# A change to a kernel

A Trainium2 kernel in raw Bass. Each change is traced through the code before it is run; then its result is given, and at the end why.

## The inputs

From the reference program:

~~~python
kernel_name = 'mk_gnn_resnorm_d2_gnn_r64_1a8d89'
~~~

The reference program's inputs, by name, type and shape:

~~~text
x: float32 [50000, 128]
src: int32 [25000]
dst: int32 [25000]
edge_attr_128: float32 [25000, 128]
L0_gnn_W1: float32 [256, 256]
L0_gnn_b1: float32 [256]
L0_gnn_W2: float32 [256, 128]
L0_gnn_b2: float32 [128]
L1_gnn_qkv_w: float32 [384, 128]
L1_gnn_qkv_b: float32 [384]
L1_gnn_out_w: float32 [128, 128]
L1_gnn_out_b: float32 [128]
~~~

## The kernel

This version passes the check below. Parts that the changes do not touch are left out, as marked.

~~~python
from contextlib import ExitStack
import concourse.bass as bass
from concourse import mybir
F32 = mybir.dt.float32
BF16 = mybir.dt.bfloat16
I32 = mybir.dt.int32
ALU = mybir.AluOpType
ACT = mybir.ActivationFunctionType
P = 128
NODES = 50000
EDGES = 25000
TILES = 4
GROUP = TILES * P
NG = -(-NODES // GROUP)
EG = -(-EDGES // GROUP)
EPAD = EG * GROUP
ET = EPAD // P
EROW = EPAD // P
HID = 256
HEADS = 8
HD = P // HEADS
EPS = 1e-5
FAR = 1.0e30
PAD_NODE = NODES
SKIP = 65536.0
ZROWS = -(-NODES // (EG * P))
ZSTEP = P * ZROWS
def build(nc, x, attr, dst_tile, next_tile, src_tile, dst_row, prev_row, first_dst, last_dst, w1, b1, w2, b2, qkv_wT, qkv_b, out_wT,
          out_b, ident_c, head_sum_c, out):
    table_d = nc.dram_tensor("table_scratch", (NODES, P), F32).ap()
    same_d = nc.dram_tensor("same_scratch", (EPAD,), BF16).ap()
    reset_d = nc.dram_tensor("reset_scratch", (EPAD,), BF16).ap()
    rcount_d = nc.dram_tensor("rcount_scratch", (EPAD,), F32).ap()
    bias_d = nc.dram_tensor("bias_scratch", (6, P), BF16).ap()
    ctx = ExitStack()
    with ctx:
        def sb(name, shape, dt=F32):
            return ctx.enter_context(nc.sbuf_tensor(name, shape, dt))
        def sem(name):
            return ctx.enter_context(nc.semaphore(name))
        ident = sb("ident", [P, P])
        head_sum = sb("head_sum", [P, P])
        w1_sb = sb("w1_sb", [P, 2, HID])
        w2_sb = sb("w2_sb", [P, 2, P])
        qkvw_sb = sb("qkvw_sb", [P, 3 * P])
        outw_sb = sb("outw_sb", [P, P])
        b1_sb = sb("b1_sb", [P, 2])
        qkvb_sb = sb("qkvb_sb", [P, 3])
        outb_bc = sb("outb_bc", [P, P])
        bias_row = sb("bias_row", [1, 2, P])
# ... lines 51 to 53 left out
        ones3 = sb("ones3", [3, P], BF16)
        one1 = sb("one1", [1, 1])
        eps = sb("eps", [P, 1])
        zeros = sb("zeros", [P, 4 * P])
        src_i = sb("src_i", [P, ET], I32)
        scatter_i = sb("scatter_i", [P, ET], I32)
        gather_i = sb("gather_i", [P, ET], I32)
        rcount_t = sb("rcount_t", [P, ET])
        start_row = sb("start_row", [1, P + 1])
        start_in = sb("start_in", [P, 1])
        needs = sb("needs", [P, 3])
        needs_i = sb("needs_i", [1, 3 * P], I32)
# ... lines 66 to 68 left out
        rows = sb("rows", [P, EG, TILES, P])
        attr_sb = sb("attr_sb", [P, 4, TILES, P])
        attr_tail = sb("attr_tail", [P, TILES, P])
        same_sb = sb("same_sb", [P, 4, GROUP], BF16)
        sumT = sb("sumT", [P, 4, GROUP])
        xn = sb("xn", [P, 4, TILES, P])
        an = sb("an", [P, 4, TILES, P])
# ... lines 76 to 89 left out
        def lend(tensor, n, cols, dt=F32, parts=P):
            flat = tensor[:, :, :, :].rearrange("p a b c -> p (a b c)")[0:parts, n * EROW:n * EROW + cols]
            return flat if dt == F32 else flat.bitcast(dt)
# ... lines 93 to 96 left out
        rcount_r = lend(x1, 0, EROW)
        dst_i, next_i = lend(x1, 1, EROW, I32), lend(x1, 2, EROW, I32)
        dst_f, next_f, inner_f, scatter_f = (lend(x1, n, EROW) for n in (3, 4, 5, 6))
        first_i, first_f, first_c = lend(x1, 7, EG, I32, NG), lend(x1, 8, EG, parts=NG), lend(x1, 9, EG, parts=NG)
        edge_end_i, edge_end = lend(o2, 0, 1, I32), lend(o2, 1, 1)
        last_i, last_f = lend(o2, 2, 1, I32, EG), lend(o2, 3, 1, parts=EG)
        base_i, base_f, base_c = lend(o2, 4, NG, I32, EG), lend(o2, 5, NG, parts=EG), lend(o2, 6, NG, parts=EG)
        zbase_i, zbase_f, zbase_c = lend(o2, 7, EG, I32, EG), lend(o2, 8, EG, parts=EG), lend(o2, 9, EG, parts=EG)
        same_bf = sb("same_bf", [P, EROW], BF16)
        reset_bf = sb("reset_bf", [P, EROW], BF16)
        rcount_l = xn[0:ET // 2, 0, 0:2, :]
        src_idx = sb("src_idx", [P, 4, TILES], I32)
        out_idx = sb("out_idx", [P, 4, TILES], I32)
        xs = attr_sb
        reset_sb = same_sb
        xsT, xdT = xT, aT
        qT, keep = hT[:, 0, 0, :], hT[:, 0, 1, :]
        qk = hT[:, 1, :, :]
# ... lines 115 to 121 left out
        rden = sb("rden", [P, TILES, HEADS])
        z3, o3 = xn, an
        xd = sb("xd", [P, 2, GROUP])
        st3 = sb("st3", [P, TILES, 6])
        mv3 = sb("mv3", [P, 4, TILES, 2])
        sd3 = sb("sd3", [P, 4, TILES])
        rs3 = sb("rs3", [P, 4, TILES])
        nb3 = sb("nb3", [P, 4, TILES])
        banks = [ctx.enter_context(nc.psum_tensor(f"bank{i}", [P, GROUP], F32)) for i in range(8)]
        names = """weights_in rows_in tiles_in attr_tail_in zeroed gate_act bias_out bias_in masks_out rcount_out rcount_in
            consts_set zeros_set iota_done gate_sp gate_dve setup_v setup_t setup_c gate
            a_T a_scan a_back a_mean
            n_T n_evac n_h n_relu n_y n_z n_stats n_aggr n_sd n_rs n_x1 n_z2 n_stats2 n_aggr2 n_sd2 n_rs2 n_nb2 n_out needs_made
            e_idx e_idx2 e_xd e_T e_evac e_q e_k e_v e_qT e_vT e_qk e_s e_mx e_keep e_drop e_rise e_decay e_prob e_pv e_den e_acc
            e_back e_rden e_attn e_attnT e_attnTs e_o e_z e_stats e_aggr e_sd e_rs e_nb e_out e_carry scattered stored needs_in""".split()
        s = {n: sem(n) for n in names}
        attr_in = [sem(f"attr_in{k}") for k in range(4)]
        zero_out = [sem(f"zero_out{k}") for k in range(4)]
        dst_in = [sem(f"dst_in{k}") for k in range(4)]
        same_in = [sem(f"same_in{k}") for k in range(4)]
        mean_out = [sem(f"mean_out{k}") for k in range(4)]
# ... lines 143 to 147 left out
        o3_out = [sem(f"o3_out{k}") for k in range(4)]
        def steps(eng, total, lag, body, begin=0):
            first = -(-(4 + lag) // 4) * 4
            last = (total - 1) // 4 * 4
            for g in range(begin, first):
                body(g, g % 4, g // 4)
            with eng.Fori(first // 4, last // 4) as i:
                for k in range(4):
                    body(i * 4 + k, k, i)
            for g in range(last, total + lag):
                body(g, g % 4, g // 4)
        def inside(g, total):
            return not isinstance(g, int) or 0 <= g < total
        def wait(eng, semaphore, value):
            if not isinstance(value, int) or value > 0:
                eng.wait_ge(semaphore, value)
        def slot_count(g, k, per, back=0):
            if isinstance(g, int):
                return ((g - k) // 4 + 1 - back) * per
            return (g - k) * (per // 4) + (1 - back) * per
        def node_base(g):
            return min(g * GROUP, NODES - GROUP) if isinstance(g, int) else g * GROUP
        def node_rows(t, g):
            return t[bass.ds(node_base(g), GROUP), :].rearrange("(p j) f -> p j f", j=TILES)
        def stand(eng, gate):
            eng.sem_inc(s[gate], 1)
        def all_uses(semaphores, total, per):
            return [(semaphores[k], slot_count((total - 1 - k) // 4 * 4 + k, k, per)) for k in range(4)]
        block = ctx.enter_context(nc.Block())
        @block.sync
        def _(sp):
            for t, src in ((cur_r, dst_row), (prev_r, prev_row)):
                sp.dma_start(t, src).then_inc(s["rows_in"], 16)
            for t, src in ((dst_i, dst_tile), (next_i, next_tile), (src_i[:, :], src_tile)):
                sp.dma_start(t, src).then_inc(s["tiles_in"], 16)
            sp.dma_start(first_i, first_dst.to_broadcast((NG, EG))).then_inc(s["needs_in"], 16)
            sp.dma_start(last_i, last_dst).then_inc(s["needs_in"], 16)
            for t, src in (
                (ident[:, :], ident_c), (head_sum[:, :], head_sum_c),
                (w1_sb[:, :, :], w1.rearrange("(c p) h -> p c h", p=P)),
                (w2_sb[:, :, :], w2.rearrange("(c p) h -> p c h", p=P)),
                (qkvw_sb[:, :], qkv_wT), (outw_sb[:, :], out_wT), (b1_sb[:, :], b1), (qkvb_sb[:, :], qkv_b),
                (outb_bc[:, :], out_b.to_broadcast((P, P))),
                (bias_row[:, 0, :], b2), (bias_row[:, 1, :], out_b),
            ):
                sp.dma_start(t, src).then_inc(s["weights_in"], 16)
            sp.wait_ge(s["zeros_set"], 2)
            full = (EDGES - (EG - 1) * GROUP) // P
            rest = EDGES - (EG - 1) * GROUP - full * P
            tail = attr[(EG - 1) * GROUP:, :]
            sp.dma_start(attr_tail[:, 0:full, :], tail[0:full * P, :].rearrange("(j p) f -> p j f", p=P))\
                .then_inc(s["attr_tail_in"], 16)
            sp.dma_start(attr_tail[0:rest, full, :], tail[full * P:full * P + rest, :])\
                .then_inc(s["attr_tail_in"], 16)
            sp.wait_ge(s["setup_v"], 9)
            sp.dma_start(same_d.rearrange("(p c) -> p c", p=P), same_bf[:, :]).then_inc(s["masks_out"], 16)
            sp.dma_start(reset_d.rearrange("(p c) -> p c", p=P), reset_bf[:, :]).then_inc(s["masks_out"], 16)
            sp.wait_ge(s["setup_v"], 14)
            sp.dma_start(rcount_d.rearrange("(p c) -> p c", p=P), rcount_r).then_inc(s["rcount_out"], 16)
            sp.wait_ge(s["rcount_out"], 16)
            sp.dma_start(rcount_l, rcount_d.rearrange("(b t p) -> t b p", b=2, p=P))\
                .then_inc(s["rcount_in"], 16)
            sp.wait_ge(s["setup_c"], 5)
            sp.dma_start(bias_d.rearrange("(a k) f -> a k f", a=1),
                         bias_part[:, :, :, :].rearrange("a k b f -> a (k b) f")).then_inc(s["bias_out"], 16)
            sp.wait_ge(s["bias_out"], 16)
            sp.dma_start(bias3[:, :, :], bias_d.rearrange("(k b) f -> k b f", b=2)).then_inc(s["bias_in"], 16)
            sp.wait_ge(s["masks_out"], 32)
            def edge_load(g, k, _=None):
                if not isinstance(g, int) or g < EG - 1:
                    wait(sp, s["a_T"], g - 3)
                    stand(sp, "gate_sp")
                    sp.dma_start(attr_sb[:, k, :, :],
                                 attr[bass.ds(g * GROUP, GROUP), :].rearrange("(j p) f -> p j f", p=P))\
                        .then_inc(attr_in[k], 16)
                if inside(g, EG):
                    wait(sp, s["a_scan"], g - 3)
                    stand(sp, "gate_sp")
                    sp.dma_start(same_sb[:, k, :],
                                 same_d[bass.ds(g * GROUP, GROUP)].unsqueeze(0).to_broadcast((P, GROUP)))\
                        .then_inc(same_in[k], 16)
            steps(sp, EG, 0, edge_load)
            sp.wait_ge(s["a_scan"], EG)
            def reset_load(g, k, _=None):
                if inside(g, EG):
                    wait(sp, s["e_keep"], g - 3)
                    stand(sp, "gate_sp")
                    sp.dma_start(reset_sb[:, k, :],
                                 reset_d[bass.ds(g * GROUP, GROUP)].unsqueeze(0).to_broadcast((P, GROUP)))\
                        .then_inc(reset_in[k], 16)
            for g in range(4):
                reset_load(g, g)
            sp.wait_ge(s["needs_made"], 1)
            def node_io(g, k, _=None):
                if inside(g, NG):
# ... lines 243 to 245 left out
                    stand(sp, "gate_sp")
                    sp.dma_start(xn[:, k, :, :], node_rows(x, g)).then_inc(node_in[k], 16)
                    sp.wait_ge(s["scattered"], need)
                    stand(sp, "gate_sp")
                    sp.dma_start(an[:, k, :, :], node_rows(table_d, g)).then_inc(node_in[k], 16)
                h, m = g - 5, (k - 5) % 4
                if inside(h, NG):
# ... lines 253 to 255 left out
                    if isinstance(h, int) and h == NG - 1:
                        sp.wait_ge(x1_out[(m - 1) % 4], slot_count(h - 1, (m - 1) % 4, 16))
                    stand(sp, "gate_sp")
                    sp.dma_start(node_rows(table_d, h), x1[:, m, :, :]).then_inc(x1_out[m], 16)
                h, m = g - 7, (k - 7) % 4
                if inside(h, NG):
                    sp.wait_ge(x1_out[m], slot_count(h, m, 16))
                    sp.sem_inc(s["stored"], 1)
                h, m = g - 8, k
                if inside(h, NG):
                    sp.wait_ge(s["n_out"], h + 1)
                    if isinstance(h, int) and h == NG - 1:
                        sp.wait_ge(o2_out[(m - 1) % 4], slot_count(h - 1, (m - 1) % 4, 16))
                    stand(sp, "gate_sp")
                    sp.dma_start(node_rows(out, h), o2[:, m, :, :]).then_inc(o2_out[m], 16)
# ... lines 271 to 273 left out
        def _(pool):
            nc.gpsimd.iota(edge_no_i, pattern=[[1, EROW]], base=0, channel_multiplier=EROW)\
                .then_inc(s["iota_done"], 1)
            nc.gpsimd.iota(edge_end_i, pattern=[[0, 1]], base=GROUP, channel_multiplier=GROUP)\
                .then_inc(s["iota_done"], 1)
            nc.gpsimd.iota(base_i, pattern=[[GROUP, NG]], base=0, channel_multiplier=0).then_inc(s["iota_done"], 1)
            nc.gpsimd.iota(zbase_i, pattern=[[ZSTEP, EG]], base=0, channel_multiplier=0).then_inc(s["iota_done"], 1)
            def scatter(target, index, source, done):
                for j in range(TILES):
                    pool.indirect_dma_start(
                        out=target, out_offset=bass.IndirectOffsetOnAxis(ap=index[:, j:j + 1], axis=0),
                        in_=source(j), in_offset=None, bounds_check=NODES - 1, oob_is_err=False,
                    ).then_inc(done, 16)
            def gather(source, index, target, done):
                for j in range(TILES):
                    pool.indirect_dma_start(
                        out=target(j), out_offset=None, in_=source,
                        in_offset=bass.IndirectOffsetOnAxis(ap=index[:, j:j + 1], axis=0),
                        bounds_check=NODES - 1, oob_is_err=False,
                    ).then_inc(done, 16)
            pool.wait_ge(s["setup_v"], 20)
            pool.wait_ge(s["needs_made"], 1)
            for g in range(EG + 2):
                k, m = g % 4, (g - 2) % 4
                if g < EG:
                    pool.wait_ge(s["a_mean"], g + 1)
                    pool.wait_ge(s["zeroed"], pool.value_load(need_zeroed[:, g:g + 1], min_val=1, max_val=EG))
                    stand(pool, "gate")
                    scatter(table_d, scatter_i[:, g * TILES:(g + 1) * TILES], lambda j: rows[:, g, j, :], mean_out[k])
                if g >= 2:
                    pool.wait_ge(mean_out[m], slot_count(g - 2, m, 64))
                    pool.sem_inc(s["scattered"], 1)
            for g in range(EG):
                pool.wait_ge(s["stored"], pool.value_load(need_stored[:, g:g + 1], min_val=1, max_val=NG))
                wait(pool, dst_in[g % 4], slot_count(g, g % 4, 64, 1))
                stand(pool, "gate")
                gather(table_d, gather_i[:, g * TILES:(g + 1) * TILES], lambda j: rows[:, g, j, :], dst_in[g % 4])
            for semaphore, count in all_uses(x1_out, NG, 16):
                pool.wait_ge(semaphore, count)
            stand(pool, "gate")
            def layer1_rows(g, k, _=None):
                if inside(g, EG):
                    wait(pool, s["e_T"], g - 3)
                    wait(pool, gathered[k], slot_count(g, k, 64, 1))
                    stand(pool, "gate")
                    nc.gpsimd.tensor_copy(src_idx[:, k, :], src_i[:, bass.ds(g * TILES, TILES)])\
                        .then_inc(s["e_idx"], 1)
                    pool.wait_ge(s["e_idx"], g + 1)
                    stand(pool, "gate")
                    gather(table_d, src_idx[:, k, :], lambda j: xs[:, k, j, :], gathered[k])
                h = g - 12
                if inside(h, EG):
                    if isinstance(h, int) and h == 0:
                        for semaphore, count in all_uses(o2_out, NG, 16):
                            pool.wait_ge(semaphore, count)
                    wait(pool, o3_out[k], slot_count(h, k, 64, 1))
                    stand(pool, "gate")
                    nc.gpsimd.tensor_copy(out_idx[:, k, :], scatter_i[:, bass.ds(h * TILES, TILES)])\
                        .then_inc(s["e_idx2"], 1)
                    pool.wait_ge(s["e_idx2"], h + 1)
                    pool.wait_ge(s["e_out"], h + 1)
                    stand(pool, "gate")
                    scatter(out, out_idx[:, k, :], lambda j: o3[:, k, j, :], o3_out[k])
            steps(pool, EG, 12, layer1_rows)
            for semaphore, count in all_uses(o3_out, EG, 64):
                pool.wait_ge(semaphore, count)
        @block.scalar
        def _(act):
            act.wait_ge(s["zeros_set"], 1)
            def zero_fill(g, k, _=None):
                if inside(g, EG):
                    if isinstance(g, int) and g == EG - 1:
                        act.wait_ge(zero_out[(k - 1) % 4], slot_count(g - 1, (k - 1) % 4, 16))
                    base = min(g * ZSTEP, NODES - ZSTEP) if isinstance(g, int) else g * ZSTEP
                    act.dma_start(table_d[bass.ds(base, ZSTEP), :].rearrange("(p a b) f -> p a (b f)", p=P, b=4),
                                  zeros[:, :].unsqueeze(1).to_broadcast((P, ZROWS // 4, 4 * P)))\
                        .then_inc(zero_out[k], 16)
                h, m = g - 3, (k - 3) % 4
                if inside(h, EG):
                    act.wait_ge(zero_out[m], slot_count(h, m, 16))
                    act.sem_inc(s["zeroed"], 1)
            steps(act, EG, 3, zero_fill)
            def node_act(g, k, _=None):
                if inside(g, NG):
                    act.wait_ge(s["n_T"], g + 1)
                    wait(act, s["n_h"], g - 1)
                    nc.scalar.activation(xT[:, k % 2, :], banks[0][:, :], ACT.Copy)
                    nc.scalar.activation(aT[:, k % 2, :], banks[1][:, :], ACT.Copy).then_inc(s["n_evac"], 1)
                h, m = g - 1, (k - 1) % 4
                if inside(h, NG):
                    act.wait_ge(s["n_h"], h + 1)
                    wait(act, s["n_y"], h - 1)
                    for c in range(2):
                        i = nc.scalar.activation(hT[:, m % 2, c, :], banks[2 + 2 * (m % 2) + c][:, :], ACT.Relu,
                                                 bias=b1_sb[:, c:c + 1])
                    i.then_inc(s["n_relu"], 1)
                h, m = g - 3, (k - 3) % 4
                if inside(h, NG):
                    act.wait_ge(s["n_aggr"], h + 1)
                    nc.scalar.activation(sd1[:, m, :], mv1[:, m, :, 1], ACT.Sqrt, bias=eps[:, :])\
                        .then_inc(s["n_sd"], 1)
                h, m = g - 5, (k - 5) % 4
                if inside(h, NG):
                    act.wait_ge(s["n_aggr2"], h + 1)
                    nc.scalar.activation(sd2[:, m, :], mv2[:, m, :, 1], ACT.Sqrt, bias=eps[:, :])\
                        .then_inc(s["n_sd2"], 1)
                h, m = g - 6, (k - 6) % 4
                if inside(h, NG):
                    act.wait_ge(s["n_nb2"], h + 1)
                    for j in range(TILES):
                        i = nc.scalar.activation(o2[:, m, j, :], o2[:, m, j, :], ACT.Identity,
                                                 bias=nb2[:, m, j:j + 1], scale=rs2[:, m, j:j + 1])
                    i.then_inc(s["n_out"], 1)
# ... lines 387 to 392 left out
            def row_copy(h, m):
                if inside(h, EG):
                    act.wait_ge(dst_in[m], slot_count(h, m, 64))
                    wait(act, s["e_T"], h - 1)
                    nc.scalar.activation(xd[:, m % 2, :],
                                         rows[:, bass.ds(h, 1), :, :].rearrange("p g j f -> p (g j f)"), ACT.Copy)\
                        .then_inc(s["e_xd"], 1)
            row_copy(0, 0)
            def edge_act(g, k, q):
# ... lines 402 to 407 left out
                if inside(g, EG):
                    act.wait_ge(s["e_T"], g + 1)
                    wait(act, s["e_v"], g - 1)
                    nc.scalar.activation(xsT[:, k % 2, :], banks[0][:, :], ACT.Copy)
                    nc.scalar.activation(xdT[:, k % 2, :], banks[1][:, :], ACT.Copy).then_inc(s["e_evac"], 1)
                h, m = g - 1, (k - 1) % 4
                if inside(h, EG):
# ... lines 415 to 423 left out
                if inside(h, EG):
                    act.wait_ge(s["e_attnT"], h + 1)
                    wait(act, s["e_o"], h)
                    nc.scalar.activation(attnT, banks[6][:, :], ACT.Copy).then_inc(s["e_attnTs"], 1)
                h, m = g - 8, k
                if inside(h, EG):
# ... lines 430 to 445 left out
        def _(dve):
            V = nc.vector
            done = [0, 0]
            def then(ins):
                done[0] += 1
                ins.then_inc(s["setup_v"], 1)
                dve.wait_ge(s["setup_v"], done[0])
            def thenc(ins):
                done[1] += 1
                ins.then_inc(s["setup_c"], 1)
                dve.wait_ge(s["setup_c"], done[1])
            V.memset(zeros[:, :], 0.0).then_inc(s["zeros_set"], 1)
            V.memset(attr_tail[:, :, :], 0.0).then_inc(s["zeros_set"], 1)
            V.memset(ones3[:, :], 1.0)
# ... lines 460 to 462 left out
            V.memset(eps[:, :], EPS).then_inc(s["consts_set"], 1)
            dve.wait_ge(s["rows_in"], 32)
            dve.wait_ge(s["iota_done"], 4)
            dve.wait_ge(s["consts_set"], 1)
# ... lines 467 to 482 left out
            then(V.reciprocal(rcount_r, count_r))
            dve.wait_ge(s["tiles_in"], 48)
            then(V.tensor_copy(dst_f, dst_i))
            then(V.tensor_copy(next_f, next_i))
# ... lines 487 to 489 left out
            then(V.tensor_scalar(gather_i[:, :], dst_f, float(NODES - 1), None, ALU.min))
            dve.wait_ge(s["needs_in"], 32)
            then(V.memset(needs[:, :], 1.0))
            then(V.tensor_copy(first_f, first_i))
# ... lines 494 to 499 left out
            then(V.tensor_scalar(base_c, base_f, last_f, None, ALU.is_le, ALU.add, accum_out=needs[0:EG, 1:2]))
            then(V.tensor_scalar(zbase_c, zbase_f, last_f, None, ALU.is_le, ALU.add, accum_out=needs[0:EG, 2:3]))
            dve.wait_ge(s["setup_t"], 3)
            V.tensor_scalar(needs_i[:, :], banks[5][0:1, 0:3 * P], 1.0, None, ALU.max).then_inc(s["needs_made"], 1)
            dve.wait_ge(s["weights_in"], 16 * 11)
            thenc(V.tensor_copy(bias_part[:, 0, :, :], bias_row[:, :, :]))
            thenc(V.tensor_tensor(bias_left[:, 0, :, :], bias_row[:, :, :], bias_part[:, 0, :, :], ALU.subtract))
            thenc(V.tensor_copy(bias_part[:, 1, :, :], bias_left[:, 0, :, :]))
            thenc(V.tensor_tensor(bias_left[:, 1, :, :], bias_left[:, 0, :, :], bias_part[:, 1, :, :], ALU.subtract))
            thenc(V.tensor_copy(bias_part[:, 2, :, :], bias_left[:, 1, :, :]))
            dve.wait_ge(s["setup_t"], 5)
            for b in range(2):
                V.tensor_copy(rcount_t[:, b * (ET // 2):(b + 1) * (ET // 2)], banks[4 + b][:, 0:ET // 2])\
                    .then_inc(s["setup_c"], 1)
            def sums(g, k, _=None):
                if inside(g, EG):
                    dve.wait_ge(s["a_T"], g + 1)
                    dve.wait_ge(same_in[k], slot_count(g, k, 16))
                    wait(dve, s["a_back"], g - 3)
                    wait(dve, s["a_scan"], g)
                    start = 0.0 if isinstance(g, int) and g == 0 else sumT[:, (k - 1) % 4, GROUP - 1:GROUP]
                    V.tensor_tensor_scan(sumT[:, k, :], same_sb[:, k, :], banks[k % 2][:, :], start,
                                         ALU.mult, ALU.add).then_inc(s["a_scan"], 1)
                h, m = g - 1, (k - 1) % 4
                if inside(h, EG):
                    dve.wait_ge(s["a_back"], h + 1)
                    for j in range(TILES):
                        i = V.tensor_scalar(rows[:, bass.ds(h, 1), j, :].rearrange("p g f -> p (g f)"),
                                            banks[2 + m % 2][:, j * P:(j + 1) * P],
                                            rcount_t[:, bass.ds(h * TILES + j, 1)], None, ALU.mult)
                    i.then_inc(s["a_mean"], 1)
            steps(dve, EG, 1, sums)
            def norm_stats(z, stats, mv, stats_done, mv_done, h):
                for j in range(TILES):
                    i = V.bn_stats(stats[:, j, :], z[:, j, :])
                i.then_inc(stats_done, 1)
                dve.wait_ge(stats_done, h + 1)
                stand(dve, "gate_dve")
                for j in range(TILES):
                    i = V.bn_aggr(mv[:, j, :], stats[:, j, :])
                i.then_inc(mv_done, 1)
            def node_dve(g, k, _=None):
                h, m = g - 2, (k - 2) % 4
                if inside(h, NG):
                    dve.wait_ge(s["n_y"], h + 1)
                    wait(dve, x1_out[m], slot_count(h, m, 16, 1))
                    V.tensor_tensor(x1[:, m, :, :].rearrange("p j f -> p (j f)"), banks[6 + m % 2][:, :],
                                    xn[:, m, :, :].rearrange("p j f -> p (j f)"), ALU.add).then_inc(s["n_z"], 1)
# ... lines 548 to 559 left out
                if inside(h, NG):
                    dve.wait_ge(s["n_x1"], h + 1)
                    wait(dve, o2_out[m], slot_count(h, m, 16, 1))
                    V.tensor_tensor(o2[:, m, :, :], x1[:, m, :, :],
                                    outb_bc[:, :].unsqueeze(1).to_broadcast((P, TILES, P)), ALU.add)\
# ... lines 565 to 575 left out
            def edge_dve(g, k, q):
# ... lines 577 to 586 left out
                if inside(h, EG):
# ... lines 588 to 592 left out
                    V.tensor_tensor(attn[:, :, :].rearrange("p j (h d) -> p (j h) d", d=HD),
                                    banks[6][:, :].rearrange("p (a d) -> p a d", d=HD),
                                    rden[:, :, :].rearrange("p j h -> p (j h)").unsqueeze(2)
                                    .to_broadcast((P, TILES * HEADS, HD)), ALU.mult).then_inc(s["e_attn"], 1)
                h, m = g - 1, (k - 1) % 4
                if inside(h, EG):
# ... lines 599 to 604 left out
                if inside(h, EG):
                    dve.wait_ge(s["e_s"], h + 1)
                    dve.wait_ge(reset_in[m], slot_count(h, m, 16))
                    wait(dve, s["e_carry"], h)
                    V.tensor_tensor_scan(mx[:, m, 1:GROUP + 1], reset_sb[:, m, :], banks[5][:, :],
                                         mx[:, m, 0:1], ALU.min, ALU.max).then_inc(s["e_mx"], 1)
                    dve.wait_ge(s["e_mx"], h + 1)
                    V.tensor_copy(mx[:, (m + 1) % 4, 0:1], mx[:, m, GROUP:GROUP + 1]).then_inc(s["e_carry"], 1)
# ... lines 613 to 648 left out
        @block.tensor
        def _(pe):
            T = nc.tensor
            pe.wait_ge(s["weights_in"], 16 * 11)
            pe.wait_ge(s["consts_set"], 1)
            pe.wait_ge(s["setup_v"], 9)
            T.transpose(banks[7][0:1, 0:P], start_r[:, EROW - 1:EROW], ident[:, :]).then_inc(s["setup_t"], 1)
            pe.wait_ge(s["setup_v"], 10)
            T.matmul(banks[6][:, 0:1], start_row[:, 0:P], one1[:, :], start=True, stop=True)\
                .then_inc(s["setup_t"], 1)
            pe.wait_ge(s["setup_v"], 29)
            for c in range(3):
                i = T.transpose(banks[5][0:1, c * P:(c + 1) * P], needs[:, c:c + 1], ident[:, :])
            i.then_inc(s["setup_t"], 1)
            pe.wait_ge(s["needs_made"], 1)
            pe.wait_ge(s["rcount_in"], 16)
            for b in range(2):
                T.transpose(banks[4 + b][:, 0:ET // 2], rcount_l[:, b, :], ident[0:ET // 2, 0:ET // 2])\
                    .then_inc(s["setup_t"], 1)
            pe.wait_ge(s["attr_tail_in"], 32)
            def edge_sums(g, k, _=None):
                if inside(g, EG):
                    last = isinstance(g, int) and g == EG - 1
                    if not last:
                        pe.wait_ge(attr_in[k], slot_count(g, k, 16))
                    wait(pe, s["a_scan"], g - 1)
                    for j in range(TILES):
                        src = attr_tail[:, j, :] if last else attr_sb[:, k, j, :]
                        i = T.transpose(banks[k % 2][:, j * P:(j + 1) * P], src, ident[:, :])
                    i.then_inc(s["a_T"], 1)
                h, m = g - 1, (k - 1) % 4
                if inside(h, EG):
                    pe.wait_ge(s["a_scan"], h + 1)
                    wait(pe, s["a_mean"], h - 1)
                    for j in range(TILES):
                        i = T.transpose(banks[2 + m % 2][:, j * P:(j + 1) * P], sumT[:, m, j * P:(j + 1) * P],
                                        ident[:, :])
                    i.then_inc(s["a_back"], 1)
            steps(pe, EG, 1, edge_sums)
            pe.wait_ge(s["a_mean"], EG)
            pe.wait_ge(s["setup_c"], 7)
            pe.wait_ge(s["bias_in"], 16)
            def node_pe(g, k, _=None):
                if inside(g, NG):
                    pe.wait_ge(node_in[k], slot_count(g, k, 32))
                    wait(pe, s["n_evac"], g)
                    for src, bank in ((xn, 0), (an, 1)):
                        for j in range(TILES):
                            i = T.transpose(banks[bank][:, j * P:(j + 1) * P], src[:, k, j, :], ident[:, :])
                    i.then_inc(s["n_T"], 1)
                h, m = g - 1, (k - 1) % 4
                if inside(h, NG):
                    pe.wait_ge(s["n_evac"], h + 1)
                    wait(pe, s["n_relu"], h - 1)
                    for c in range(2):
                        bank = banks[2 + 2 * (m % 2) + c]
                        T.matmul(bank[:, :], w1_sb[:, 0, c * P:(c + 1) * P], xT[:, m % 2, :], start=True, stop=False)
                        i = T.matmul(bank[:, :], w1_sb[:, 1, c * P:(c + 1) * P], aT[:, m % 2, :],
                                     start=False, stop=True)
                    i.then_inc(s["n_h"], 1)
                h, m = g - 2, (k - 2) % 4
                if inside(h, NG):
                    pe.wait_ge(s["n_relu"], h + 1)
                    wait(pe, s["n_z"], h - 1)
                    bank = banks[6 + m % 2]
                    T.matmul(bank[:, :], ones3[:, :], bias3[:, 0, :].unsqueeze(1).to_broadcast((3, TILES, P)),
                             start=True, stop=False)
                    for j in range(TILES):
                        for c in range(2):
                            i = T.matmul(bank[:, j * P:(j + 1) * P], hT[:, m % 2, c, j * P:(j + 1) * P],
                                         w2_sb[:, c, :], start=False, stop=(c == 1 and j == TILES - 1))
                    i.then_inc(s["n_y"], 1)
            steps(pe, NG, 2, node_pe)
            pe.wait_ge(s["n_z"], NG)
            pe.wait_ge(s["n_relu"], NG)
            def edge_pe(g, k, _=None):
                if inside(g, EG):
                    pe.wait_ge(gathered[k], slot_count(g, k, 64))
                    wait(pe, s["e_evac"], g)
                    for j in range(TILES):
# ... lines 729 to 778 left out
def kernel(x, src, dst, edge_attr_128, L0_gnn_W1, L0_gnn_b1, L0_gnn_W2, L0_gnn_b2, L1_gnn_qkv_w, L1_gnn_qkv_b,
# ... lines 780 to 783 left out
    src, dst = np.asarray(src), np.asarray(dst)
# ... lines 785 to 792 left out
        "dst_tile": dst_p.reshape(ET, P).T, "next_tile": next_p.reshape(ET, P).T, "src_tile": src_p.reshape(ET, P).T,
# ... lines 794 to 804 left out
    args = {k: nc.dram_tensor(k, v.shape, mybir.dt.from_np(v.dtype), kind="ExternalInput").ap()
            for k, v in ins.items()}
    out = nc.dram_tensor("out", (NODES, P), F32, kind="ExternalOutput").ap()
# ... lines 808 to 811 left out
~~~

## The check

Each version is built for the chip and then run in the instruction-level simulator with its race detector on. The run must end, and the outputs must be finite and agree with the reference within bounds. A version can fail by a data race, a semaphore race, a deadlock, NaN or inf, wrong values, a read of memory that it has not written, or a refusal by the build. The simulator fills memory that was never written with NaN and refuses most reads of bytes that still belong to an earlier tile.

## Change 1, to the kernel above

~~~diff
--- before.py
+++ after.py
@@ -25,6 +25,8 @@
 SKIP = 65536.0
 ZROWS = -(-NODES // (EG * P))
 ZSTEP = P * ZROWS
+ZFIRST = 10
+ZEARLY = ZFIRST + EG // 2
 def build(nc, x, attr, dst_tile, next_tile, src_tile, dst_row, prev_row, first_dst, last_dst, w1, b1, w2, b2, qkv_wT, qkv_b, out_wT,
           out_b, ident_c, head_sum_c, out):
     table_d = nc.dram_tensor("table_scratch", (NODES, P), F32).ap()
@@ -69,7 +71,7 @@
         rows = sb("rows", [P, EG, TILES, P])
         attr_sb = sb("attr_sb", [P, 4, TILES, P])
         attr_tail = sb("attr_tail", [P, TILES, P])
-        same_sb = sb("same_sb", [P, 4, GROUP], BF16)
+        reset_sb = sb("reset_sb", [P, 4, GROUP], BF16)
         sumT = sb("sumT", [P, 4, GROUP])
         xn = sb("xn", [P, 4, TILES, P])
         an = sb("an", [P, 4, TILES, P])
@@ -105,10 +107,10 @@
         same_bf = sb("same_bf", [P, EROW], BF16)
         reset_bf = sb("reset_bf", [P, EROW], BF16)
         rcount_l = xn[0:ET // 2, 0, 0:2, :]
+        same_sb = an[:, 3, :, :].rearrange("p j f -> p (j f)").bitcast(BF16).rearrange("p (a e) -> p a e", e=GROUP)
         src_idx = sb("src_idx", [P, 4, TILES], I32)
         out_idx = sb("out_idx", [P, 4, TILES], I32)
         xs = attr_sb
-        reset_sb = same_sb
         xsT, xdT = xT, aT
         qT, keep = hT[:, 0, 0, :], hT[:, 0, 1, :]
         qk = hT[:, 1, :, :]
@@ -122,21 +124,23 @@
         rden = sb("rden", [P, TILES, HEADS])
         z3, o3 = xn, an
         xd = sb("xd", [P, 2, GROUP])
+        same_row = xd[0:1, :, :].rearrange("p a e -> p (a e)").bitcast(BF16).rearrange("p (a e) -> p a e", e=GROUP)
         st3 = sb("st3", [P, TILES, 6])
         mv3 = sb("mv3", [P, 4, TILES, 2])
         sd3 = sb("sd3", [P, 4, TILES])
         rs3 = sb("rs3", [P, 4, TILES])
         nb3 = sb("nb3", [P, 4, TILES])
         banks = [ctx.enter_context(nc.psum_tensor(f"bank{i}", [P, GROUP], F32)) for i in range(8)]
-        names = """weights_in rows_in tiles_in attr_tail_in zeroed gate_act bias_out bias_in masks_out rcount_out rcount_in
+        names = """weights_in ident_in bias_row_in zero_first rows_in tiles_in attr_tail_in zeroed gate_act bias_out bias_in masks_out rcount_out rcount_in
             consts_set zeros_set iota_done gate_sp gate_dve setup_v setup_t setup_c gate
-            a_T a_scan a_back a_mean
+            a_T a_same a_scan a_back a_mean a_mean_act
             n_T n_evac n_h n_relu n_y n_z n_stats n_aggr n_sd n_rs n_x1 n_z2 n_stats2 n_aggr2 n_sd2 n_rs2 n_nb2 n_out needs_made
             e_idx e_idx2 e_xd e_T e_evac e_q e_k e_v e_qT e_vT e_qk e_s e_mx e_keep e_drop e_rise e_decay e_prob e_pv e_den e_acc
             e_back e_rden e_attn e_attnT e_attnTs e_o e_z e_stats e_aggr e_sd e_rs e_nb e_out e_carry scattered stored needs_in""".split()
         s = {n: sem(n) for n in names}
         attr_in = [sem(f"attr_in{k}") for k in range(4)]
-        zero_out = [sem(f"zero_out{k}") for k in range(4)]
+        zero_out = [sem(f"zero_out{k}") for k in range(2)]
+        zero_late = [sem(f"zero_late{k}") for k in range(4)]
         dst_in = [sem(f"dst_in{k}") for k in range(4)]
         same_in = [sem(f"same_in{k}") for k in range(4)]
         mean_out = [sem(f"mean_out{k}") for k in range(4)]
@@ -169,6 +173,10 @@
             return min(g * GROUP, NODES - GROUP) if isinstance(g, int) else g * GROUP
         def node_rows(t, g):
             return t[bass.ds(node_base(g), GROUP), :].rearrange("(p j) f -> p j f", j=TILES)
+        def node_zeros(g, k):
+            per = ZSTEP // GROUP
+            assert ZSTEP % GROUP == 0 and 4 % per == 0
+            return g // per + 1 if isinstance(g, int) else (g - k) // per + k // per + 1
         def stand(eng, gate):
             eng.sem_inc(s[gate], 1)
         def all_uses(semaphores, total, per):
@@ -178,19 +186,31 @@
         def _(sp):
             for t, src in ((cur_r, dst_row), (prev_r, prev_row)):
                 sp.dma_start(t, src).then_inc(s["rows_in"], 16)
-            for t, src in ((dst_i, dst_tile), (next_i, next_tile), (src_i[:, :], src_tile)):
-                sp.dma_start(t, src).then_inc(s["tiles_in"], 16)
-            sp.dma_start(first_i, first_dst.to_broadcast((NG, EG))).then_inc(s["needs_in"], 16)
-            sp.dma_start(last_i, last_dst).then_inc(s["needs_in"], 16)
-            for t, src in (
-                (ident[:, :], ident_c), (head_sum[:, :], head_sum_c),
-                (w1_sb[:, :, :], w1.rearrange("(c p) h -> p c h", p=P)),
-                (w2_sb[:, :, :], w2.rearrange("(c p) h -> p c h", p=P)),
-                (qkvw_sb[:, :], qkv_wT), (outw_sb[:, :], out_wT), (b1_sb[:, :], b1), (qkvb_sb[:, :], qkv_b),
-                (outb_bc[:, :], out_b.to_broadcast((P, P))),
-                (bias_row[:, 0, :], b2), (bias_row[:, 1, :], out_b),
-            ):
-                sp.dma_start(t, src).then_inc(s["weights_in"], 16)
+            sp.dma_start(ident[:, :], ident_c).then_inc(s["ident_in"], 16)
+            def attr_load(g, k):
+                wait(sp, s["a_T"], g - 3)
+                stand(sp, "gate_sp")
+                sp.dma_start(attr_sb[:, k, :, :],
+                             attr[bass.ds(g * GROUP, GROUP), :].rearrange("(j p) f -> p j f", p=P))\
+                    .then_inc(attr_in[k], 16)
+            for g in range(4):
+                attr_load(g, g)
+            sp.wait_ge(s["setup_v"], 5)
+            sp.dma_start(same_d.rearrange("(p c) -> p c", p=P), same_bf[:, :]).then_inc(s["masks_out"], 16)
+            sp.dma_start(reset_d.rearrange("(p c) -> p c", p=P), reset_bf[:, :]).then_inc(s["masks_out"], 16)
+            sp.wait_ge(s["setup_v"], 14)
+            sp.dma_start(rcount_d.rearrange("(p c) -> p c", p=P), rcount_r).then_inc(s["rcount_out"], 16)
+            sp.wait_ge(s["masks_out"], 32)
+            def mask_load(g, k):
+                wait(sp, s["a_T"], g - 3)
+                stand(sp, "gate_sp")
+                sp.dma_start(same_row[:, k, :], same_d[bass.ds(g * GROUP, GROUP)].unsqueeze(0))\
+                    .then_inc(same_in[k], 16)
+            for g in range(4):
+                mask_load(g, g)
+            sp.wait_ge(s["rcount_out"], 16)
+            sp.dma_start(rcount_l, rcount_d.rearrange("(b t p) -> t b p", b=2, p=P))\
+                .then_inc(s["rcount_in"], 16)
             sp.wait_ge(s["zeros_set"], 2)
             full = (EDGES - (EG - 1) * GROUP) // P
             rest = EDGES - (EG - 1) * GROUP - full * P
@@ -199,35 +219,17 @@
                 .then_inc(s["attr_tail_in"], 16)
             sp.dma_start(attr_tail[0:rest, full, :], tail[full * P:full * P + rest, :])\
                 .then_inc(s["attr_tail_in"], 16)
-            sp.wait_ge(s["setup_v"], 9)
-            sp.dma_start(same_d.rearrange("(p c) -> p c", p=P), same_bf[:, :]).then_inc(s["masks_out"], 16)
-            sp.dma_start(reset_d.rearrange("(p c) -> p c", p=P), reset_bf[:, :]).then_inc(s["masks_out"], 16)
-            sp.wait_ge(s["setup_v"], 14)
-            sp.dma_start(rcount_d.rearrange("(p c) -> p c", p=P), rcount_r).then_inc(s["rcount_out"], 16)
-            sp.wait_ge(s["rcount_out"], 16)
-            sp.dma_start(rcount_l, rcount_d.rearrange("(b t p) -> t b p", b=2, p=P))\
-                .then_inc(s["rcount_in"], 16)
             sp.wait_ge(s["setup_c"], 5)
             sp.dma_start(bias_d.rearrange("(a k) f -> a k f", a=1),
                          bias_part[:, :, :, :].rearrange("a k b f -> a (k b) f")).then_inc(s["bias_out"], 16)
+            def edge_load(g, k, _=None):
+                if not isinstance(g, int) or 4 <= g < EG - 1:
+                    attr_load(g, k)
+                if not isinstance(g, int) or 4 <= g < EG:
+                    mask_load(g, k)
+            steps(sp, EG, 0, edge_load)
             sp.wait_ge(s["bias_out"], 16)
             sp.dma_start(bias3[:, :, :], bias_d.rearrange("(k b) f -> k b f", b=2)).then_inc(s["bias_in"], 16)
-            sp.wait_ge(s["masks_out"], 32)
-            def edge_load(g, k, _=None):
-                if not isinstance(g, int) or g < EG - 1:
-                    wait(sp, s["a_T"], g - 3)
-                    stand(sp, "gate_sp")
-                    sp.dma_start(attr_sb[:, k, :, :],
-                                 attr[bass.ds(g * GROUP, GROUP), :].rearrange("(j p) f -> p j f", p=P))\
-                        .then_inc(attr_in[k], 16)
-                if inside(g, EG):
-                    wait(sp, s["a_scan"], g - 3)
-                    stand(sp, "gate_sp")
-                    sp.dma_start(same_sb[:, k, :],
-                                 same_d[bass.ds(g * GROUP, GROUP)].unsqueeze(0).to_broadcast((P, GROUP)))\
-                        .then_inc(same_in[k], 16)
-            steps(sp, EG, 0, edge_load)
-            sp.wait_ge(s["a_scan"], EG)
             def reset_load(g, k, _=None):
                 if inside(g, EG):
                     wait(sp, s["e_keep"], g - 3)
@@ -246,6 +248,10 @@
                     stand(sp, "gate_sp")
                     sp.dma_start(xn[:, k, :, :], node_rows(x, g)).then_inc(node_in[k], 16)
                     sp.wait_ge(s["scattered"], need)
+                    stand(sp, "gate_sp")
+                    sp.wait_ge(s["zeroed"], node_zeros(g, k))
+                    if isinstance(g, int) and g == 3:
+                        sp.wait_ge(s["a_scan"], EG)
                     stand(sp, "gate_sp")
                     sp.dma_start(an[:, k, :, :], node_rows(table_d, g)).then_inc(node_in[k], 16)
                 h, m = g - 5, (k - 5) % 4
@@ -297,6 +303,7 @@
                 k, m = g % 4, (g - 2) % 4
                 if g < EG:
                     pool.wait_ge(s["a_mean"], g + 1)
+                    pool.wait_ge(s["a_mean_act"], g + 1)
                     pool.wait_ge(s["zeroed"], pool.value_load(need_zeroed[:, g:g + 1], min_val=1, max_val=EG))
                     stand(pool, "gate")
                     scatter(table_d, scatter_i[:, g * TILES:(g + 1) * TILES], lambda j: rows[:, g, j, :], mean_out[k])
@@ -339,21 +346,68 @@
                 pool.wait_ge(semaphore, count)
         @block.scalar
         def _(act):
+            for t, src in ((dst_i, dst_tile), (next_i, next_tile), (src_i[:, :], src_tile)):
+                act.dma_start(t, src).then_inc(s["tiles_in"], 16)
+            act.dma_start(first_i, first_dst.to_broadcast((NG, EG))).then_inc(s["needs_in"], 16)
+            act.dma_start(last_i, last_dst).then_inc(s["needs_in"], 16)
+            act.dma_start(bias_row[:, 0, :], b2).then_inc(s["bias_row_in"], 16)
+            act.dma_start(bias_row[:, 1, :], out_b).then_inc(s["bias_row_in"], 16)
             act.wait_ge(s["zeros_set"], 1)
-            def zero_fill(g, k, _=None):
+            act.wait_ge(s["rows_in"], 32)
+            def zero_fill(z, done):
+                base = min(z * ZSTEP, NODES - ZSTEP) if isinstance(z, int) else z * ZSTEP
+                act.dma_start(table_d[bass.ds(base, ZSTEP), :].rearrange("(p a b) f -> p a (b f)", p=P, b=4),
+                              zeros[:, :].unsqueeze(1).to_broadcast((P, ZROWS // 4, 4 * P))).then_inc(done, 16)
+            for z in range(ZFIRST):
+                zero_fill(z, s["zero_first"])
+            for t, src in (
+                (w1_sb[:, :, :], w1.rearrange("(c p) h -> p c h", p=P)),
+                (w2_sb[:, :, :], w2.rearrange("(c p) h -> p c h", p=P)),
+                (head_sum[:, :], head_sum_c), (qkvw_sb[:, :], qkv_wT), (outw_sb[:, :], out_wT),
+                (b1_sb[:, :], b1), (qkvb_sb[:, :], qkv_b), (outb_bc[:, :], out_b.to_broadcast((P, P))),
+            ):
+                act.dma_start(t, src).then_inc(s["weights_in"], 16)
+            act.wait_ge(s["setup_c"], 7)
+            def mean_act(g, k, _=None):
+                if k % 2 == 1 and (not isinstance(g, int) or g < EG):
+                    slot = k // 2
+                    if not isinstance(g, int) or g >= 4:
+                        act.wait_ge(zero_out[slot], slot_count(g, k, 16, 1))
+                        act.sem_inc(s["zeroed"], 1)
+                    z = (g - k) // 2 + slot + ZFIRST
+                    zero_fill(z, zero_out[slot])
                 if inside(g, EG):
-                    if isinstance(g, int) and g == EG - 1:
-                        act.wait_ge(zero_out[(k - 1) % 4], slot_count(g - 1, (k - 1) % 4, 16))
-                    base = min(g * ZSTEP, NODES - ZSTEP) if isinstance(g, int) else g * ZSTEP
-                    act.dma_start(table_d[bass.ds(base, ZSTEP), :].rearrange("(p a b) f -> p a (b f)", p=P, b=4),
-                                  zeros[:, :].unsqueeze(1).to_broadcast((P, ZROWS // 4, 4 * P)))\
-                        .then_inc(zero_out[k], 16)
-                h, m = g - 3, (k - 3) % 4
-                if inside(h, EG):
-                    act.wait_ge(zero_out[m], slot_count(h, m, 16))
+                    act.wait_ge(s["a_T"], g + 1)
+                    wait(act, s["a_scan"], g - 1)
+                    nc.scalar.activation(same_sb[:, k % 2, :], banks[4 + k % 2][:, :], ACT.Copy)\
+                        .then_inc(s["a_same"], 1)
+                h, m = g - 1, (k - 1) % 4
+                if inside(h, EG):
+                    act.wait_ge(s["a_back"], h + 1)
+                    for j in range(TILES // 2, TILES):
+                        i = nc.scalar.activation(rows[:, bass.ds(h, 1), j, :].rearrange("p g f -> p (g f)"),
+                                                 banks[2 + m % 2][:, j * P:(j + 1) * P], ACT.Copy,
+                                                 scale=rcount_t[:, bass.ds(h * TILES + j, 1)])
+                    i.then_inc(s["a_mean_act"], 1)
+            act.wait_ge(s["zero_first"], 16 * ZFIRST)
+            act.sem_inc(s["zeroed"], ZFIRST)
+            steps(act, EG, 1, mean_act)
+            for slot in range(2):
+                act.wait_ge(zero_out[slot], slot_count(EG // 4 * 4 - 4 + 2 * slot + 1, 2 * slot + 1, 16))
+                act.sem_inc(s["zeroed"], 1)
+            def late_fill(z):
+                n = z - ZEARLY
+                if n - 3 >= 0:
+                    act.wait_ge(zero_late[(n - 3) % 4], ((n - 3) // 4 + 1) * 16)
                     act.sem_inc(s["zeroed"], 1)
-            steps(act, EG, 3, zero_fill)
+                if z < EG:
+                    if z == EG - 1:
+                        act.wait_ge(zero_late[(n - 1) % 4], ((n - 1) // 4 + 1) * 16)
+                    zero_fill(z, zero_late[n % 4])
             def node_act(g, k, _=None):
+                if isinstance(g, int) and ZEARLY + 2 * g < EG + 3:
+                    late_fill(ZEARLY + 2 * g)
+                    late_fill(ZEARLY + 2 * g + 1)
                 if inside(g, NG):
                     act.wait_ge(s["n_T"], g + 1)
                     wait(act, s["n_h"], g - 1)
@@ -500,8 +554,8 @@
             then(V.tensor_scalar(base_c, base_f, last_f, None, ALU.is_le, ALU.add, accum_out=needs[0:EG, 1:2]))
             then(V.tensor_scalar(zbase_c, zbase_f, last_f, None, ALU.is_le, ALU.add, accum_out=needs[0:EG, 2:3]))
             dve.wait_ge(s["setup_t"], 3)
-            V.tensor_scalar(needs_i[:, :], banks[5][0:1, 0:3 * P], 1.0, None, ALU.max).then_inc(s["needs_made"], 1)
-            dve.wait_ge(s["weights_in"], 16 * 11)
+            V.tensor_scalar(needs_i[:, :], banks[7][0:1, 0:3 * P], 1.0, None, ALU.max).then_inc(s["needs_made"], 1)
+            dve.wait_ge(s["bias_row_in"], 32)
             thenc(V.tensor_copy(bias_part[:, 0, :, :], bias_row[:, :, :]))
             thenc(V.tensor_tensor(bias_left[:, 0, :, :], bias_row[:, :, :], bias_part[:, 0, :, :], ALU.subtract))
             thenc(V.tensor_copy(bias_part[:, 1, :, :], bias_left[:, 0, :, :]))
@@ -509,21 +563,20 @@
             thenc(V.tensor_copy(bias_part[:, 2, :, :], bias_left[:, 1, :, :]))
             dve.wait_ge(s["setup_t"], 5)
             for b in range(2):
-                V.tensor_copy(rcount_t[:, b * (ET // 2):(b + 1) * (ET // 2)], banks[4 + b][:, 0:ET // 2])\
+                V.tensor_copy(rcount_t[:, b * (ET // 2):(b + 1) * (ET // 2)], banks[6][:, b * P:b * P + ET // 2])\
                     .then_inc(s["setup_c"], 1)
             def sums(g, k, _=None):
                 if inside(g, EG):
-                    dve.wait_ge(s["a_T"], g + 1)
-                    dve.wait_ge(same_in[k], slot_count(g, k, 16))
+                    dve.wait_ge(s["a_same"], g + 1)
                     wait(dve, s["a_back"], g - 3)
                     wait(dve, s["a_scan"], g)
                     start = 0.0 if isinstance(g, int) and g == 0 else sumT[:, (k - 1) % 4, GROUP - 1:GROUP]
-                    V.tensor_tensor_scan(sumT[:, k, :], same_sb[:, k, :], banks[k % 2][:, :], start,
+                    V.tensor_tensor_scan(sumT[:, k, :], same_sb[:, k % 2, :], banks[k % 2][:, :], start,
                                          ALU.mult, ALU.add).then_inc(s["a_scan"], 1)
                 h, m = g - 1, (k - 1) % 4
                 if inside(h, EG):
                     dve.wait_ge(s["a_back"], h + 1)
-                    for j in range(TILES):
+                    for j in range(TILES // 2):
                         i = V.tensor_scalar(rows[:, bass.ds(h, 1), j, :].rearrange("p g f -> p (g f)"),
                                             banks[2 + m % 2][:, j * P:(j + 1) * P],
                                             rcount_t[:, bass.ds(h * TILES + j, 1)], None, ALU.mult)
@@ -649,7 +702,7 @@
         @block.tensor
         def _(pe):
             T = nc.tensor
-            pe.wait_ge(s["weights_in"], 16 * 11)
+            pe.wait_ge(s["ident_in"], 16)
             pe.wait_ge(s["consts_set"], 1)
             pe.wait_ge(s["setup_v"], 9)
             T.transpose(banks[7][0:1, 0:P], start_r[:, EROW - 1:EROW], ident[:, :]).then_inc(s["setup_t"], 1)
@@ -658,12 +711,11 @@
                 .then_inc(s["setup_t"], 1)
             pe.wait_ge(s["setup_v"], 29)
             for c in range(3):
-                i = T.transpose(banks[5][0:1, c * P:(c + 1) * P], needs[:, c:c + 1], ident[:, :])
+                i = T.transpose(banks[7][0:1, c * P:(c + 1) * P], needs[:, c:c + 1], ident[:, :])
             i.then_inc(s["setup_t"], 1)
-            pe.wait_ge(s["needs_made"], 1)
             pe.wait_ge(s["rcount_in"], 16)
             for b in range(2):
-                T.transpose(banks[4 + b][:, 0:ET // 2], rcount_l[:, b, :], ident[0:ET // 2, 0:ET // 2])\
+                T.transpose(banks[6][:, b * P:b * P + ET // 2], rcount_l[:, b, :], ident[0:ET // 2, 0:ET // 2])\
                     .then_inc(s["setup_t"], 1)
             pe.wait_ge(s["attr_tail_in"], 32)
             def edge_sums(g, k, _=None):
@@ -674,18 +726,23 @@
                     wait(pe, s["a_scan"], g - 1)
                     for j in range(TILES):
                         src = attr_tail[:, j, :] if last else attr_sb[:, k, j, :]
-                        i = T.transpose(banks[k % 2][:, j * P:(j + 1) * P], src, ident[:, :])
-                    i.then_inc(s["a_T"], 1)
+                        T.transpose(banks[k % 2][:, j * P:(j + 1) * P], src, ident[:, :])
+                    pe.wait_ge(same_in[k], slot_count(g, k, 16))
+                    T.matmul(banks[4 + k % 2][:, :], ones3[0:1, :], same_row[:, k, :], start=True, stop=True)\
+                        .then_inc(s["a_T"], 1)
                 h, m = g - 1, (k - 1) % 4
                 if inside(h, EG):
                     pe.wait_ge(s["a_scan"], h + 1)
                     wait(pe, s["a_mean"], h - 1)
+                    wait(pe, s["a_mean_act"], h - 1)
                     for j in range(TILES):
                         i = T.transpose(banks[2 + m % 2][:, j * P:(j + 1) * P], sumT[:, m, j * P:(j + 1) * P],
                                         ident[:, :])
                     i.then_inc(s["a_back"], 1)
             steps(pe, EG, 1, edge_sums)
             pe.wait_ge(s["a_mean"], EG)
+            pe.wait_ge(s["a_mean_act"], EG)
+            pe.wait_ge(s["weights_in"], 16 * 8)
             pe.wait_ge(s["setup_c"], 7)
             pe.wait_ge(s["bias_in"], 16)
             def node_pe(g, k, _=None):
~~~

### Trace

1. Hunks in order.
   - Constants: ZFIRST=10, ZEARLY=10+24=34 (EG=49, NG=98, ET=196, ZROWS=8, ZSTEP=1024).
   - `reset_sb` takes the old `same_sb` bytes. `same_sb` becomes a bf16 view of `an[:,3]`, and `same_row` a one-partition view of `xd`.
   - New semaphores: `ident_in`, `bias_row_in`, `zero_first`, `a_same`, `a_mean_act`, `zero_late`. `zero_out` shrinks to two.
   - `node_zeros` is added.
   - SP: attribute loads come first, mask stores wait for `setup_v` 5, masks load as single rows, and the `a_scan` EG wait goes.
   - `node_io` gains `zeroed` and `a_scan` waits. Pool gains an `a_mean_act` wait.
   - ACT issues weights, zero fills, the mask copy and half of the means.
   - DVE reads needs from bank 7 and reciprocals from bank 6, and does half of the means.
   - PE broadcasts the mask by matmul into banks 4/5.

2. Views. `an[:,3]` is 512 fp32 per partition, so 1024 bf16, viewed `[128,2,512]`. `xd[0:1]` is 1024 fp32, so 2048 bf16, viewed `[1,4,512]`. Shapes agree with `k%2` and `k`. SBUF does not grow, since `reset_sb` replaces an equal tensor.

3. Is the mask row overwritten too early? `mask_load(4)` waits `a_T` 1, and `a_T` is on the matmul that reads `same_row[:,0]` at g=0. `mask_load(48)` waits 45, set by g=44, the same slot. `attr_load` uses the same count, and the matmul follows the transposes; the Trainium skill states that matmuls complete in program order. No early overwrite.

4. Mask broadcast. `T.matmul(banks[4 + k % 2][:, :], ones3[0:1, :], same_row[:, k, :]` has K=1, M=128, N=512, both operands bf16, with an fp32 result in one bank. At g=2 PE waits `a_scan` 1, and scan 0 waited `a_same` 1, so ACT has left bank 4. ACT at g=2 waits `a_scan` 1 before rewriting `same_sb` slot 0. The scan waits `a_same` g+1, which carries `a_T`. The copied values are mask values.

5. Does `same_sb` meet the node load of `an[:,3]`? The first such load is g=3, an int trip, and waits `a_scan` EG=49. All scans, hence all mask copies, are done. `rcount_l` lies in `xn[:,0]`; `node_io` 0 follows `mask_load(48)`, which waits `a_T` 45, and PE read `rcount_l` before any `a_T`. The removed `a_scan` wait is covered for both. `reset_load` now targets separate bytes.

6. Setup banks. Needs go to bank 7 after `setup_v` 29, when DVE has consumed the earlier start row. Reciprocal transposes fill bank 6 columns 0:98 and 128:226; DVE waits `setup_t` 5 and reads after both. PE no longer waits `needs_made`, but it writes bank 6 while DVE reads bank 7. These are separate banks.

7. Early zero fills. Odd g from 1 to 47 gives z=10,11,12,...,33. At g=5 ACT waits `zero_out[0]` 16; at g=9, 32. Drain: g=45 and g=47 each give 12*16=192. `zeroed` reaches 10, then 34. Each `zero_out` semaphore has one fill in flight.

8. Late fills. Trips g=0..8 pass z=34..51, all Python ints since the act loop's prologue is longer than that. z=37 waits `zero_late[0]` 16. z=48 (n=14) waits n=11 (48) and n=13 (64), so its overlap at row 48976 follows z=47. n=17 accounts for n=14. The total is 34+15=49. `node_zeros`: g=0 gives 1, g=50 gives 26, g=97 gives 49.

9. Could late fills starve the scatters? `node_act(0)` issues 34 and 35 before waiting `n_T` 1, which needs scatters for the first node rows. With edges in destination order, early node groups need early edge groups and few zeros, and 34 are already counted. The `need` lines in `node_io` are partly left out. No cycle shows in the printed lines.

10. Waits at start. ACT issues tiles, needs and bias rows before any wait. SP issues `rcount_l` and the tail before waiting `setup_c` 5. PE reaches `setup_t` 5 from these, DVE reaches `setup_c` 7, ACT proceeds. No cycle. Weights: eight DMAs, and PE waits 128. DVE's first read of `outb_bc` follows PE's results, so it inherits that wait.

11. `setup_v` 5 instead of 9 for `same_bf` and `reset_bf`: their writers are in left-out lines, so this is not judged. Whether the lends in the left-out lines touch `attr_sb` is likewise unseen. Floor division of a loop expression in `node_zeros` and `mean_act` rests on unknown builder behaviour.

12. Means. DVE reads `banks[2 + m % 2][:, j * P:(j + 1) * P]` for j=0,1 after `a_back` h+1. ACT reads the same bank for j=2,3 after the same `a_back` h+1. Output rows are disjoint, and Pool waits both counts. PE's reuse of the bank waits both `a_mean` and `a_mean_act` h-1. Is anything between the two readers? At h=0, both are released by `a_back` 1. DVE does scan 1 and then its mean; ACT does mask copy 1 and then its mean. Scan 1 follows `a_same` 2, but ACT's mean comes after that increment, so it is not ordered with DVE's. The same holds at h=20 (both wait 21, bank 2) and at h=48 (bank 2), where no scan delays DVE at all.

13. Do disjoint columns excuse it? The Trainium skill's PSUM page counts accesses by bank and 32-partition quadrant, and states that a ScalarE read with a VectorE read at once raises `PSUM_COLLISION`, disjoint columns included. Bank 2 or 3 is read on all 128 partitions by both engines. At h=48 both engines wait for the very same increment with no other work between. The pair stays open.

14. Weighing. Mask pipeline, zero accounting, aliases and setup banks close. The open fault is the split of one PSUM bank between ACT and DVE with no ordering, present from the first mean group. The doubt is whether the checker counts two reads as a bank conflict. The forecast is a PSUM bank conflict on bank 2 or 3.

Verdict before the run: it fails with a data race (chance of passing: 42 in 100).

### Result

The version failed with a data race.

~~~text
PsumBankConflict: PSUM bank conflict (core 0): Activation READ(bank2) and the earlier DVE READ(bank2) both use PSUM bank 2, partitions 0-31, and nothing orders them: the earlier instruction is DVE instruction #48 and engine Activation is only synchronized with DVE instructions through #45.
Prior Instruction I-5436 : DVE TensorScalarPtr out=[dt.float32@rows_set+128:[[25088, 128], [1, 128]]] in=[dt.float32@bank2_set+128:[[512, 128], [1, 128]], dt.float32@rcount_t_set+1:[[196, 128], [1, 1]]] op0=AluOpType.mult reverse0=False op1=AluOpType.bypass reverse1=False apply_transpose=False is_tensor_scalar_addr=False is_scalar_tensor_tensor=False is_tensor_tensor_scan=False negate_second_output=False  update:S[a_mean]++1
Current Instruction I-4201 : ACT Activation wait:S[a_back]>=1 out=[dt.float32@rows_set+256:[[25088, 128], [1, 128]]] in=[dt.float32@bank2_set+256:[[512, 128], [1, 128]], 0, dt.float32@rcount_t_set+2:[[196, 128], [1, 1]], 0] func=ActivationFunctionType.Copy 
~~~

## Trying a fix

Steps 12 and 13 found this fault. At h=0 in `bank2`, the DVE mean that updates `a_mean` and the ACT mean waiting `a_back` 1 are unordered; ACT knows DVE only through #45, not #48. Separate banks for the two halves keep the split concurrent.

~~~diff
--- before.py
+++ after.py
@@ -387,5 +387,5 @@
                     for j in range(TILES // 2, TILES):
                         i = nc.scalar.activation(rows[:, bass.ds(h, 1), j, :].rearrange("p g f -> p (g f)"),
-                                                 banks[2 + m % 2][:, j * P:(j + 1) * P], ACT.Copy,
+                                                 banks[6 + m % 2][:, j * P:(j + 1) * P], ACT.Copy,
                                                  scale=rcount_t[:, bass.ds(h * TILES + j, 1)])
                     i.then_inc(s["a_mean_act"], 1)
@@ -737,5 +737,6 @@
                     wait(pe, s["a_mean_act"], h - 1)
                     for j in range(TILES):
-                        i = T.transpose(banks[2 + m % 2][:, j * P:(j + 1) * P], sumT[:, m, j * P:(j + 1) * P],
+                        i = T.transpose(banks[(2 if j < TILES // 2 else 6) + m % 2][:, j * P:(j + 1) * P],
+                                        sumT[:, m, j * P:(j + 1) * P],
                                         ident[:, :])
                     i.then_inc(s["a_back"], 1)
~~~

DVE reads banks 2 and 3, ACT reads 6 and 7. The setup reads of banks 6 and 7 precede scan 0 on DVE, and the first back transpose waits `a_scan` 1. Reuse waits both mean counts, and the node phase waits `a_mean_act` EG. No allocation or count changes. The remaining risk is a fault hidden behind the first: the `an` and `xd` aliases, late fills against scatters, or left-out lines. Chance of passing: 77 in 100.

The patched version passed the check.

The run confirms that no conflict remains and that the aliases and late fills pass this check; the patched version was not run on a chip. The patch cures the fault: DVE reads banks 2 and 3, ACT reads banks 6 and 7, with no wait added. It gives up no part of the change, only the idleness of banks 6 and 7 during the edge sums. A wait of ACT on `a_mean` h+1 would also do, at the cost of the overlap between the halves.

## Why change 1 failed

The deciding rule counts accesses by bank and 32-partition quadrant, reads against reads included, so disjoint columns do not separate two engines. It comes from the message and from the Trainium skill's PSUM page. Before the change DVE alone evacuated all four tiles, so no two engines read the bank.

A chip is harmed too when the reads overlap: the skill page measured ScalarE and VectorE reads, disjoint columns included, raising `PSUM_COLLISION` and mostly returning wrong data. This kernel was not run on a chip.

The trace in hindsight. Step 12 decided it, and step 13 supplied the rule that disjoint columns do not excuse it. The zero counts recount to 10, 34 and 49, and `node_zeros` to 1, 26 and 49.

Step 14's doubt, whether the checker counts two reads as a conflict, is settled by the message. The doubts of step 11 (`setup_v` 5, left-out lends, floor division of a loop expression) and of step 9 (the `need` lines) rested on left-out lines or the builder. The patched version leaves those lines alone and passes, so they do not fail this check; that settles nothing about a chip.

To carry over. When the evacuation of one PSUM bank is split between ScalarE and VectorE, check whether both can read that bank in the same 32-partition quadrant with nothing that orders the two reads, as after a single producer increment. Disjoint columns do not separate them; a different bank, a different quadrant or an ordering wait does.
